# A change to a kernel

A Trainium2 kernel in Tile for eight cores. Each change is traced through the code before it is run; then its result is given, and at the end why.

## The inputs

From the reference program:

~~~python
kernel_name = 'mk_seq_postln_d1_jaxref_r4_f3a9bd'
~~~

The reference program's inputs, by name, type and shape, before any split over the cores:

~~~text
L0_attn_x: bfloat16 [8, 512, 256]
L0_attn_Wqkv: bfloat16 [256, 768]
L0_attn_Wo: bfloat16 [256, 256]
L0_ffn_norm_weight: bfloat16 [256]
L0_ffn_router_w: bfloat16 [8, 256]
L0_ffn_sw1: bfloat16 [256, 1024]
L0_ffn_sb1: bfloat16 [1024]
L0_ffn_sw2: bfloat16 [1024, 256]
L0_ffn_sb2: bfloat16 [256]
L0_ffn_ew1: bfloat16 [8, 256, 1024]
L0_ffn_eb1: bfloat16 [8, 1024]
L0_ffn_ew2: bfloat16 [8, 1024, 256]
L0_ffn_eb2: bfloat16 [8, 256]
~~~

## The kernel

This version passes the check below. Parts that the changes do not touch are left out, as marked.

~~~python
from contextlib import ExitStack
import numpy as np
from concourse import mybir
import concourse.bass as bass
BF = mybir.dt.bfloat16
F32 = mybir.dt.float32
U32 = mybir.dt.uint32
AF = mybir.ActivationFunctionType
OP = mybir.AluOpType
AX = mybir.AxisListType
C = 96
def input_shard_spec():
    return {"L0_attn_x": (("core_a", "core_b", "hbm"), None, None)}
def _consts():
    p = np.arange(128)
    cb = np.zeros((128, 128 * 3 + C + 8), np.float32)
    cb[:, 0:128] = np.eye(128)
    cb[:, 128:256] = p[:, None] < p[None, :]
    cb[:, 256:384] = 1.0
    cb[:, 384:384 + C] = np.arange(1, C + 1)[None]
    cb[:, 384 + C - 1] = -1.0
    cb[:, 384 + C:] = (p[:, None] // 16) == np.arange(8)[None]
    inv = 1.0 / 10000.0 ** (np.arange(0, 16, 2) / 16)
    fr = np.outer(np.arange(512), inv)
    emb = np.concatenate([fr, fr], -1)
    cos = np.cos(emb).T
    sin = np.sin(emb).T.copy()
    sin[:8] *= -1.0
    tab = np.concatenate([np.tile(cos, (8, 1)), np.tile(sin, (8, 1))], 1)
    cf = np.zeros((128, 128 + 8 + 2 + 4 + 48 + 1), np.float32)
    cf[:, 0:128] = np.eye(128)
    cf[:, 128:136] = np.arange(8)[None]
    cf[:, 136] = (p // 16) % 2 == 0
    cf[:, 137] = (p // 16) % 2 == 1
    cf[:, 138:142] = -0.5
    wm = np.zeros((128, 6, 8), np.float32)
    for t in range(4):
        for i in range(2):
            wm[i * 64:(i + 1) * 64, t, 2 * t + i] = 1
    for t in range(2):
        for i in range(4):
            wm[i * 32:(i + 1) * 32 - 1, 4 + t, 4 * t + i] = 1
    cf[:, 142:190] = wm.reshape(128, 48)
    cf[31::32, 190] = 1.0
    return cb, tab, cf
def kernel(tc, ins, outs):
    nc = tc.nc
    import ml_dtypes
# ... lines 49 to 53 left out
    with (
        tc.tile_pool(name="w", bufs=1) as wp,
        tc.tile_pool(name="s", bufs=2) as sp,
    ):
        x_sb = wp.tile([128, 4, 256], BF, name="x_sb")
        nc.sync.dma_start(out=x_sb[:], in_=x[0].rearrange("(a p) d -> p a d", p=128))
        cb = wp.tile([128, 384 + C + 8], BF, name="cb")
        nc.scalar.dma_start(out=cb[:, 0:128], in_=cb_d[:, 0:128])
        wqkv = wp.tile([128, 2, 768], BF, name="wqkv")
        wsrc = ins["L0_attn_Wqkv"].rearrange("(c p) n -> p c n", p=128)
        nc.sync.dma_start(out=wqkv[:, :, 256:512], in_=wsrc[:, :, 256:512])
        nc.scalar.dma_start(out=wqkv[:, :, 0:256], in_=wsrc[:, :, 0:256])
        tab = wp.tile([128, 2, 512], BF, name="tab")
        nc.scalar.dma_start(out=tab[:], in_=tab_d[:].rearrange("p (c n) -> p c n", c=2))
        nc.sync.dma_start(out=wqkv[:, :, 512:768], in_=wsrc[:, :, 512:768])
        cf = wp.tile([128, 191], F32, name="cf")
        nc.sync.dma_start(out=cf[:], in_=cf_d[:])
        nc.sync.dma_start(out=cb[:, 128:], in_=cb_d[:, 128:])
        R = wp.tile([128, 128], BF, name="R")
        nc.gpsimd.memset(R[:], 0.0)
        nc.sync.dma_start(out=R[0:64], in_=ins["L0_ffn_eb1"].rearrange("e (m p) -> (e m) p", p=128))
        nc.sync.dma_start(out=R[64:72], in_=ins["L0_ffn_sb1"].rearrange("(m p) -> m p", p=128))
        nc.sync.dma_start(out=R[72:74], in_=ins["L0_ffn_norm_weight"].rearrange("(m p) -> m p", p=128))
        nc.sync.dma_start(out=R[74:90], in_=ins["L0_ffn_router_w"].rearrange("e (c p) -> (e c) p", p=128))
        wo = wp.tile([128, 2, 256], BF, name="wo")
        nc.sync.dma_start(out=wo[:], in_=ins["L0_attn_Wo"].rearrange("(c p) n -> p c n", p=128))
        sw1 = wp.tile([128, 2, 1024], BF, name="sw1")
        nc.sync.dma_start(out=sw1[:], in_=ins["L0_ffn_sw1"].rearrange("(c p) n -> p c n", p=128))
        w1 = [wp.tile([128, 2, 1024], BF, name=f"w1_{e}") for e in range(8)]
        w2 = [wp.tile([128, 8, 256], BF, name=f"w2_{e}") for e in range(8)]
        for e in range(8):
            nc.sync.dma_start(out=w1[e][:], in_=ins["L0_ffn_ew1"][e].rearrange("(c p) n -> p c n", p=128))
            nc.sync.dma_start(out=w2[e][:], in_=ins["L0_ffn_ew2"][e].rearrange("(c p) n -> p c n", p=128))
        b2 = wp.tile([9, 256], BF, name="b2")
        nc.sync.dma_start(out=b2[0:8], in_=ins["L0_ffn_eb2"][:, :])
        nc.sync.dma_start(out=b2[8:9], in_=ins["L0_ffn_sb2"].rearrange("(o n) -> o n", o=1))
        sw2 = wp.tile([128, 8, 256], BF, name="sw2")
        nc.sync.dma_start(out=sw2[:], in_=ins["L0_ffn_sw2"].rearrange("(c p) n -> p c n", p=128))
        ident = cb[:, 0:128]
        tri = cb[:, 128:256]
        ones = cb[:, 256:384]
        iota1 = cb[:, 384:384 + C]
        identf = cf[:, 0:128]
        iota8 = cf[:, 128:136]
        me = cf[:, 136:137]
        mo = cf[:, 137:138]
        wmask = cf[:, 142:190]
        vcol = cf[:, 190:191]
        V, A, P, T = nc.vector, nc.scalar, nc.gpsimd, nc.tensor
        clk = dict(P=12.4, A=9.0, D=9.2, G=9.4)
        ev = {}
        cols = []
        INF = 1e9
        def rdy(keys):
            return max([ev.get(k, INF) if isinstance(k, (str, tuple)) else k for k in keys] + [0.0])
        def run(e, cost, dep=0.0, key=None):
            s = max(clk[e], dep)
            clk[e] = s + cost
            if key is not None:
                ev[key] = clk[e] + 0.1
            return clk[e] + 0.1
        def mm(out, lhsT, rhs, start=True, stop=True, n=None, cost=None, w=1.0):
            T.matmul(out, lhsT=lhsT, rhs=rhs, start=start, stop=stop)
            n = n or rhs.free_size()
            c = cost if cost is not None else max(0.027, n * 0.000513 + 0.002)
            clk["P"] += c
            cols.append((clk["P"], n * w))
        def tp(out, in_, idn, cost=0.068):
            T.transpose(out, in_, idn)
            clk["P"] += cost
            cols.append((clk["P"], 128))
        def pend():
            return clk["P"] + 0.2
        def pick(ca, cd, dep):
            ta = max(clk["A"], dep) + ca
            td = max(clk["D"], dep) + cd
            return "A" if ta <= td else "D"
        pools = {}
        def S_tile(dt=F32):
            return pools["p"].tile([128, 2, 512 if dt == F32 else 1024], dt, name="S", tag="S", bufs=2)
        ph = dict(m=0, nb=3, b=None)
        mfree = [0.0] * 8
        def bank_ready(k=0):
            return mfree[(ph["m"] + k) % ph["nb"]]
        def bank(dt=F32):
            ph["b"] = ph["m"] % ph["nb"]
            ph["m"] += 1
            return pools["p"].tile([128, 512 if dt == F32 else 1024], dt, name="m", tag="m", bufs=ph["nb"])
        def release(t, b=None):
            mfree[ph["b"] if b is None else b] = t + 0.1
        def all_banks():
            pools["s"].close()
            pools["s"] = ExitStack()
            pools["p"] = pools["s"].enter_context(tc.tile_pool(name="ps2", bufs=1, space=bass.MemoryType.PSUM))
            t = max(mfree[0:3])
            mfree[:] = mfree[0:3] + [clk["A"] + 0.1] * 4 + [clk["D"] + 0.1]
            ph.update(m=0, nb=8)
        def evac(kind, out, in_, n, sc=None, key=None, eng=None):
            d = pend()
            ca, cd = n / 1200 + 0.06, n / 960 + 0.07
            e = eng or pick(ca, cd, d)
            if e == "A":
                if sc is None:
                    A.copy(out, in_)
                else:
                    A.activation(out, in_, AF.Copy, scale=sc)
            elif sc is None:
                V.tensor_copy(out, in_)
            else:
                V.tensor_scalar(out=out, in0=in_, scalar1=sc, scalar2=None, op0=OP.mult)
            return run(e, ca if e == "A" else cd, d, key)
        ET = mybir.EngineType
        with tc.manual_schedule(engines={ET.PE, ET.Activation, ET.DVE, ET.Pool}):
            pools["s"] = ExitStack()
            pools["p"] = pools["s"].enter_context(tc.tile_pool(name="ps", bufs=1, space=bass.MemoryType.PSUM))
            wz = wp.tile([128, 512], BF, name="wz")
# ... lines 170 to 173 left out
            va = wp.tile([128, 4, 16, 17], BF, name="va")
            P.memset(va[:, :, :, 16:17], 1.0)
            def dummy():
                b = bank()
                mm(b[:, 0:512], wz[:, 0:128], wz[:])
                release(clk["P"] - 0.1)
            xT = wp.tile([128, 2, 512], BF, name="xT")
            for c in range(2):
                pt = bank(BF)
                for a in range(4):
                    tp(pt[:, a * 128:(a + 1) * 128], x_sb[:, a, c * 128:(c + 1) * 128], ident, 0.107)
                release(evac("x", xT[:, c, :], pt[:, 0:512], 512, eng="AD"[1 - c]))
            for i in range(3):
                T.matmul(wt[:, i % 2, :], lhsT=wz[:, 0:128], rhs=wz[:], start=True, stop=True)
            clk["P"] += 1.0
            wr = wp.tile([128, 2, 512], BF, name="wr")
            src = wqkv[:, :, 0:512].rearrange("p c (h s f) -> p c h s f", s=2, f=8)
            dst = wr[:].rearrange("p c (h s f) -> p c h s f", s=2, f=8)
# ... lines 192 to 197 left out
            run("D", 0.4)
            run("A", 0.7)
            kT = [wp.tile([128, 512], BF, name=f"kT{g}") for g in range(2)]
            qE = [wp.tile([128, 512], BF, name=f"qE{g}") for g in range(2)]
            qO = [wp.tile([128, 512], BF, name=f"qO{g}") for g in range(2)]
            def rope(dstt, pa, raw, lo, n):
                t1 = sp.tile([128, 512], BF, name="t1", tag="t1", bufs=2)
                t2 = sp.tile([128, 512], BF, name="t2", tag="t2", bufs=2)
                V.tensor_tensor(out=t1[:, :n], in0=pa, in1=tab[:, 0, lo:lo + n], op=OP.mult)
                V.tensor_tensor(out=t2[:, :n], in0=raw, in1=tab[:, 1, lo:lo + n], op=OP.mult)
                V.tensor_tensor(out=dstt, in0=t1[:, :n], in1=t2[:, :n], op=OP.add)
            def proj(o, w, off, lo, n):
                for c in range(2):
                    mm(o, w[:, c, off:off + 128], xT[:, c, lo:lo + n], start=c == 0, stop=c == 1)
            def kproj(g):
# ... lines 213 to 226 left out
                raw = sp.tile([128, 512], BF, name="raw", tag="raw", bufs=3)
                A.copy(raw[:], pr)
                ta = run("A", 0.48, pend())
                rope(kT[g][:], pa, raw[:], 0, 512)
                td = run("D", 1.35, pend(), f"k{g}")
                if g:
                    release(td - 0.8, b1)
                    release(ta, b2)
            def qmask(g, lo, n, e):
                for dstt, msk in ((qE[g], me), (qO[g], mo)):
                    e.tensor_scalar(out=dstt[:, lo:lo + n], in0=qr[g][:, lo:lo + n], scalar1=msk, scalar2=None, op0=OP.mult)
            qr = [wp.tile([128, 512], BF, name=f"qr{g}") for g in range(2)]
            def qfirst(g):
                b = bank()
                proj(b[:, 0:128], wqkv, g * 128, 0, 128)
                proj(b[:, 128:256], wr, g * 128, 0, 128)
                rope(qr[g][:, 0:128], b[:, 0:128], b[:, 128:256], 0, 128)
                release(run("D", 0.6, pend()))
                qmask(g, 0, 128, V)
                run("D", 0.35, 0, f"q{g}_0")
            def qrest(g):
                yield ["bank", "bank2"]
                pa = bank()
                b1 = ph["b"]
                proj(pa[:, 0:384], wqkv, g * 128, 128, 384)
                pr = bank()
                b2 = ph["b"]
                proj(pr[:, 0:384], wr, g * 128, 128, 384)
                raw = sp.tile([128, 512], BF, name="raw", tag="raw", bufs=3)
                release(evac("r", raw[:, 0:384], pr[:, 0:384], 384, eng="A"), b2)
                rope(qr[g][:, 128:512], pa[:, 0:384], raw[:, 0:384], 128, 384)
                td = run("D", 1.1, pend())
                release(td - 0.6, b1)
                qmask(g, 128, 384, P)
                run("G", 2.3, td)
                for q in range(1, 4):
                    ev[f"q{g}_{q}"] = clk["G"] + 0.1
            def vproj():
                for a2 in range(2):
                    yield ["bank"]
                    pv = bank()
                    for j in range(2):
                        a = a2 * 2 + j
                        for c in range(2):
                            mm(pv[:, j * 256:(j + 1) * 256], xT[:, c, a * 128:(a + 1) * 128], wqkv[:, c, 512:768], start=c == 0, stop=c == 1)
                    release(evac("v", va[:, a2 * 2:a2 * 2 + 2, :, 0:16], pv[:].rearrange("p (a h f) -> p a h f", f=16, a=2), 512, key="va", eng="D"))
                    if a2 == 0:
                        ev.pop("va")
            Rt = wp.tile([128, 90], F32, name="Rt")
            ngb = wp.tile([128, 64], BF, name="ngb")
            rw = wp.tile([128, 2, 8], F32, name="rw")
# ... lines 278 to 281 left out
            meanf = wp.tile([128, 128], F32, name="meanf")
            P.memset(meanf[:], 1.0 / 256)
            def small():
# ... lines 285 to 288 left out
                for c in range(2):
                    P.tensor_scalar(out=rw[:, c, :], in0=Rt[:, 74:90].rearrange("p (e c) -> p c e", c=2)[:, c, :], scalar1=nw[:, c:c + 1], scalar2=None, op0=OP.mult)
                yield ["bank", clk["D"] + 1.0]
                pr = bank()
                for c in range(2):
                    mm(pr[:, 0:8], meanf[:], rw[:, c, :], start=c == 0, stop=c == 1, cost=0.3)
                V.tensor_tensor(out=rw[:], in0=rw[:], in1=pr[:, 0:8].unsqueeze(1).to_broadcast([128, 2, 8]), op=OP.subtract)
                release(run("D", 0.15, pend()))
                P.tensor_scalar(out=ngb[:], in0=Rt[:, 0:64], scalar1=-1.0, scalar2=None, op0=OP.mult)
                run("G", 0.5)
            on = [wp.tile([128, 256], BF, name=f"on{q}") for q in range(4)]
            PAIRS = [(g, par, ip) for g in range(2) for par in range(2) for ip in range(2)]
            Ot = {}
            pts = {}
            def emit_S(n):
                q, (g, par, ip) = n // 8, PAIRS[n % 8]
                qq = (qO if par else qE)[g]
                st = S_tile()
                for kt in range(4):
                    for b in range(2):
                        r0 = (2 * ip + b) * 32
                        mm(st[:, b, kt * 128:(kt + 1) * 128], kT[g][r0:r0 + 32, kt * 128:(kt + 1) * 128], qq[r0:r0 + 32, q * 128:(q + 1) * 128], cost=0.027, w=0.25)
                clk["P"] += 0.1
                pt = sp.tile([128, 2, 512], BF, name="pt", tag="pt", bufs=5)
                A.activation(pt[:].rearrange("p a b -> p (a b)"), st[:].rearrange("p a b -> p (a b)"), AF.Exp, scale=0.25)
                t = run("A", 0.905, pend(), f"x{n}")
                pts[n] = pt
            def emit_AV(n):
                pt = pts.pop(n)
                q, (g, par, ip) = n // 8, PAIRS[n % 8]
                if n % 8 == 0:
                    Ot[q] = pools["p"].tile([128, 16, 17], F32, name="O", tag="O", bufs=1)
                O = Ot[q]
                for b in range(2):
                    h = g * 8 + (2 * ip + b) * 2 + par
                    for kt in range(4):
                        mm(O[:, h, :], pt[:, b, kt * 128:(kt + 1) * 128], va[:, kt, h, :], start=kt == 0, stop=kt == 3, cost=0.03)
                if n % 8 == 7:
                    rec = sp.tile([128, 16, 1], F32, name="rec", tag="rec")
                    V.reciprocal(rec[:], O[:, :, 16:17])
                    V.tensor_tensor(out=on[q][:].rearrange("p (h f) -> p h f", f=16), in0=O[:, :, 0:16], in1=rec[:].to_broadcast([128, 16, 16]), op=OP.mult)
                    run("D", 0.63, pend(), f"on{q}")
            st_ = {}
            for hf in range(2):
                st_[hf] = dict(
                    nb=wp.tile([128, 2, 256], BF, name=f"nb{hf}"), x1=wp.tile([128, 2, 256], F32, name=f"x1{hf}"),
                    nTb=wp.tile([128, 2, 256], BF, name=f"nTb{hf}"), cmb=wp.tile([128, 2, 9], BF, name=f"cmb{hf}"),
                    msk=wp.tile([128, 2, 8], BF, name=f"msk{hf}"), G=wp.tile([128, 2, 768], BF, name=f"G{hf}"),
                    cmbT=wp.tile([9, 256], BF, name=f"cmbT{hf}"), hs=wp.tile([128, 8, 256], BF, name=f"hs{hf}"),
                    mine=wp.tile([128, 2, 256], BF, name=f"mine{hf}"),
                )
                P.memset(st_[hf]["cmb"][:, :, 8:9], 1.0)
            def ln_stats(src, tag):
                st6 = sp.tile([128, 6], F32, name="st6" + tag, tag="st6" + tag)
                mv = sp.tile([128, 2], F32, name="mv" + tag, tag="mv" + tag)
                V.bn_stats(st6[:], src)
                V.bn_aggr(mv[:], st6[:])
                return mv
            def rsqrt(out, in_):
                P.tensor_tensor(out=out, in0=in_, in1=cf[:, 138:139], op=OP.pow)
            def chain(q):
                hf, tt = q // 2, q % 2
                s = st_[hf]
                yield [f"on{q}", "bank"]
                onT = sp.tile([128, 2, 128], BF, name="onT", tag="onT")
# ... lines 354 to 356 left out
                t = evac("o", onT[:].rearrange("p a b -> p (a b)"), pt[:, 0:256], 256)
                release(t)
                yield [t, "bank"]
                pw = bank()
                for c in range(2):
                    mm(pw[:, 0:256], onT[:, c, :], wo[:, c, :], start=c == 0, stop=c == 1)
                r = sp.tile([128, 256], F32, name="r", tag="r")
                V.tensor_tensor(out=r[:], in0=pw[:, 0:256], in1=x_sb[:, q, :], op=OP.add)
                t = run("D", 0.34, pend())
                release(t)
                yield [t, "bank"]
                pt = bank()
                for c in range(2):
                    tp(pt[:, c * 128:(c + 1) * 128], r[:, c * 128:(c + 1) * 128], identf, 0.2)
                rT = sp.tile([128, 2, 128], F32, name="rT", tag="rT")
                tn = evac("r", rT[:].rearrange("p a b -> p (a b)"), pt[:, 0:256], 256)
                release(tn)
                mv = ln_stats(r[:], "a")
                ve = sp.tile([128, 2], F32, name="ve", tag="ve")
                V.tensor_scalar(out=ve[:, 0:1], in0=mv[:, 1:2], scalar1=1e-5, scalar2=None, op0=OP.add)
                V.scalar_tensor_tensor(out=ve[:, 1:2], in0=ve[:, 0:1], scalar=1e-8, in1=mv[:, 1:2], op0=OP.mult, op1=OP.add)
                rs = sp.tile([128, 2], F32, name="rs", tag="rs")
                rsqrt(rs[:, 1:2], ve[:, 1:2])
                rsqrt(rs[:, 0:1], ve[:, 0:1])
                t = run("D", 1.1)
                run("G", 0.5, t, f"rs{q}")
                run("G", 0.5)
                yield [tn, "bank"]
                pl = bank()
                for c in range(2):
                    mm(pl[:, 0:8], rT[:, c, :], rw[:, c, :], start=c == 0, stop=c == 1, cost=0.45)
                vm = sp.tile([128, 8], F32, name="vm", tag="vm")
                vi = sp.tile([128, 8], U32, name="vi", tag="vi")
                lg = sp.tile([128, 8], F32, name="lg", tag="lg")
                vif = sp.tile([128, 2], F32, name="vif", tag="vif")
                m1 = sp.tile([128, 8], F32, name="m1", tag="m1")
                V.tensor_copy(lg[:], pl[:, 0:8])
                release(run("D", 0.15, pend()))
                V.max(vm[:], lg[:])
                V.max_index(vi[:], vm[:], lg[:])
                V.tensor_copy(vif[:], vi[:, 0:2])
                V.tensor_scalar(out=m1[:], in0=iota8, scalar1=vif[:, 0:1], scalar2=None, op0=OP.is_equal)
                V.scalar_tensor_tensor(out=s["msk"][:, tt, :], in0=iota8, scalar=vif[:, 1:2], in1=m1[:], op0=OP.is_equal, op1=OP.add)
                tm = run("D", 1.1)
                yield ["np", f"rs{q}", tm - 1.0]
                V.tensor_scalar(out=s["nb"][:, tt, :], in0=r[:], scalar1=mv[:, 0:1], scalar2=rs[:, 1:2], op0=OP.subtract, op1=OP.mult)
                run("D", 0.33, ev[f"rs{q}"], f"nb{q}")
                P.tensor_scalar(out=s["x1"][:, tt, :], in0=r[:], scalar1=mv[:, 0:1], scalar2=rs[:, 0:1], op0=OP.subtract, op1=OP.mult)
                run("G", 1.2, 0, f"x1{q}")
                pb = sp.tile([128, 8], F32, name="pb", tag="pb")
                nrs = sp.tile([128, 1], F32, name="nrs", tag="nrs")
                V.tensor_scalar(out=nrs[:], in0=rs[:, 1:2], scalar1=-1.0, scalar2=None, op0=OP.mult)
                A.activation(pb[:], lg[:], AF.Exp, scale=nrs[:])
                te = run("A", 0.1, run("D", 0.1))
                yield [tm, "bank"]
                pc = bank()
                if tt:
                    mm(pc[:, 0:8], ones, s["msk"][:, 0, :], start=True, stop=False)
                mm(pc[:, 0:8], tri, s["msk"][:, tt, :], start=not tt, stop=True)
                pos = sp.tile([128, 8], F32, name="pos", tag="pos")
                V.scalar_tensor_tensor(out=pos[:], in0=pc[:, 0:8], scalar=1.0, in1=s["msk"][:, tt, :], op0=OP.add, op1=OP.mult)
# ... lines 418 to 438 left out
                        V.tensor_scalar(out=s["nTb"][:, c, tt * 128:(tt + 1) * 128], in0=pt[:, c * 128:(c + 1) * 128], scalar1=nw[:, c:c + 1], scalar2=None, op0=OP.mult)
                release(run(e, 0.5 if e == "A" else 0.42, pend(), f"nTb{q}"))
                yield ["np", te]
                den = sp.tile([128, 1], F32, name="den", tag="den")
# ... lines 443 to 446 left out
                V.reciprocal(den[:], den[:])
                V.scalar_tensor_tensor(out=s["cmb"][:, tt, 0:8], in0=pb[:], scalar=den[:], in1=s["msk"][:, tt, :], op0=OP.mult, op1=OP.mult)
                t = run("D", 1.15, te)
                P.tensor_copy(Gv[:, :, 31], s["cmb"][:, tt, 0:8])
                run("G", 0.2, t, f"cm{q}")
                yield [t, "bank"]
                pt = bank(BF)
                tp(pt[0:9, 0:128], s["cmb"][:, tt, :], ident)
                release(evac("c", s["cmbT"][:, tt * 128:(tt + 1) * 128], pt[0:9, 0:128], 128, key=f"ct{q}"))
            def shared(hf, lo, n, qs):
                s = st_[hf]
                per = 512 // n
                for m0 in range(0, 8, per):
                    yield [f"nTb{q}" for q in qs] + ["bank", 24.0]
                    b = bank()
                    for j in range(per):
                        for c in range(2):
                            mm(b[:, j * n:(j + 1) * n], sw1[:, c, (m0 + j) * 128:(m0 + j + 1) * 128], s["nTb"][:, c, lo:lo + n], start=c == 0, stop=c == 1)
                    ca, cd = per * (n / 1200 + 0.06), per * (n / 960 + 0.07)
                    e = pick(ca, cd, pend())
                    for j in range(per):
                        o, i, bi = s["hs"][:, m0 + j, lo:lo + n], b[:, j * n:(j + 1) * n], sb1T[:, m0 + j:m0 + j + 1]
                        if e == "A":
                            A.activation(o, i, AF.Relu, bias=bi)
                        else:
                            V.tensor_scalar(out=o, in0=i, scalar1=bi, scalar2=0.0, op0=OP.add, op1=OP.max)
                    release(run(e, ca if e == "A" else cd, pend(), f"hs{hf}_{lo}"))
            def moe_gather(hf):
                s = st_[hf]
                qs = (2 * hf, 2 * hf + 1)
                XT = sp.tile([128, 2, 8, C], BF, name="XT", tag="XT")
                s["XT"] = XT
                for lo, wd, o in ((0, 64, 0), (64, 32, 512)):
                    for c in range(2):
                        yield [f"G{q}" for q in qs] + [f"nb{q}" for q in qs] + ["bank"] + ([f"cm{q}" for q in qs] if lo else [])
                        pg = bank()
                        for tt in range(2):
                            mm(pg[:, 0:8 * wd], s["nb"][:, tt, c * 128:(c + 1) * 128], s["G"][:, tt, o:o + 8 * wd], start=tt == 0, stop=tt == 1)
                        release(evac("g", XT[:, c, :, lo:lo + wd], pg[:, 0:8 * wd].rearrange("p (e s) -> p e s", s=wd), 8 * wd, nw[:, c:c + 1], key=f"XT{hf}_{lo}_{c}"))
            def moe_ffn1(hf):
# ... lines 487 to 489 left out
                for e in range(8):
                    h = sp.tile([128, 8, C], BF, name="hT", tag="hT", bufs=8)
# ... lines 492 to 510 left out
            def moe_aux(hf):
                s = st_[hf]
                qs = (2 * hf, 2 * hf + 1)
                ST = sp.tile([128, 6, 256], BF, name="ST", tag="ST")
                ws = sp.tile([128, 6], F32, name="ws", tag="ws")
                wt8 = sp.tile([128, 6, 8], F32, name="wt8", tag="wt8")
                s["ST"], s["ws"] = ST, ws
                yield [f"G{q}" for q in qs] + [f"cm{q}" for q in qs] + ["bank"]
                pws = bank()
                for t6 in range(6):
                    for tt in range(2):
                        mm(pws[:, t6 * 8:t6 * 8 + 8], s["G"][:, tt, t6 * 128:(t6 + 1) * 128], s["cmb"][:, tt, 0:8], start=tt == 0, stop=tt == 1, cost=0.03)
                V.tensor_tensor(out=wt8[:].rearrange("p a b -> p (a b)"), in0=pws[:, 0:48], in1=wmask, op=OP.mult)
                release(run("D", 0.13, pend()))
                V.tensor_reduce(ws[:], wt8[:], axis=AX.X, op=OP.add)
                V.tensor_scalar(out=ws[:, 4:6], in0=ws[:, 4:6], scalar1=vcol, scalar2=None, op0=OP.add)
                run("D", 0.5, 0, f"ws{hf}")
                for lo, hi in ((0, 4), (4, 6)):
                    yield ["bank"]
# ... lines 530 to 535 left out
            def moe_ffn2(hf):
                s = st_[hf]
                ysb = sp.tile([128, 6, 256], BF, name="ysb", tag="ysb")
                s["ysb"] = ysb
                for t6 in (0, 1, 4, 2, 3, 5):
                    es, lo, w = ((2 * t6, 2 * t6 + 1), 0, 64) if t6 < 4 else (tuple(range(4 * (t6 - 4), 4 * (t6 - 4) + 4)), 64, 32)
                    for i, e in enumerate(es):
                        pass
                    yield [f"h{hf}_{e}_{m}" for e in es for m in (0, 4)] + [f"ws{hf}", "bank"] + [24.1 + 3.2 * e for e in es]
                    py = bank()
                    for m in range(8):
                        for i, e in enumerate(es):
                            mm(py[i * w:(i + 1) * w, 0:256], s["hT"][e][:, m, lo:lo + w], w2[e][:, m, :], start=m == 0, stop=m == 7, cost=0.133 / len(es) + 0.004)
                    release(evac("y", ysb[:, t6, :], py[:, 0:256], 256, s["ws"][:, t6:t6 + 1], key=f"y{hf}_{t6}"))
            def moe_out(hf, tt):
                s = st_[hf]
                q = 2 * hf + tt
                ks = [f"hs{hf}_{tt * 128}"] if hf == 0 else ["hs1_0"]
                yield [f"y{hf}_{t}" for t in range(6)] + ks + [f"ST{hf}_0", f"ST{hf}_4", f"x1{q}", f"ct{q}", "bank", 50.0]
                o = bank()[:, 0:256]
                bk = ph["b"]
                sl = slice(tt * 128, (tt + 1) * 128)
                for m in range(8):
                    mm(o, s["hs"][:, m, sl], sw2[:, m, :], start=m == 0, stop=False)
                mm(o, s["cmbT"][:, sl], b2[:], start=False, stop=False)
                for t6 in range(6):
                    mm(o, s["ST"][:, t6, sl], s["ysb"][:, t6, :], start=False, stop=t6 == 5)
                z = sp.tile([128, 256], F32, name="z", tag="z")
                V.tensor_tensor(out=z[:], in0=o, in1=s["x1"][:, tt, :], op=OP.add)
                release(run("D", 0.34, pend()), bk)
                mv = ln_stats(z[:], "z")
                rs = sp.tile([128, 1], F32, name="rz", tag="rz")
                V.tensor_scalar(out=rs[:], in0=mv[:, 1:2], scalar1=1e-5, scalar2=None, op0=OP.add)
                rsqrt(rs[:], rs[:])
                run("G", 0.5, run("D", 0.9), f"rz{q}")
                yield ["np", f"rz{q}"]
                V.tensor_scalar(out=s["mine"][:, tt, :], in0=z[:], scalar1=mv[:, 0:1], scalar2=rs[:], op0=OP.subtract, op1=OP.mult)
                run("D", 0.33, ev[f"rz{q}"], f"mine{q}")
                if tt == 1:
                    send(hf)
            def send(hf):
                s = st_[hf]
                every = [wp.tile([128, 8, 256], BF, name=f"every{hf}_{tt}") for tt in range(2)]
                with tc.collective(replica_groups=[list(range(8))], shared_outs=[e[:] for e in every], sems=2) as cc:
                    for tt in range(2):
                        cc.remote_dma_broadcast_einops(every[tt][:], s["mine"][:, tt, :], remote_sem=cc.sems[tt], repeat="R p f -> S p R f")
                    for tt in range(2):
                        cc.wait_inc(cc.sems[tt], 16, acquire=[every[tt][:]])
                        q = 2 * hf + tt
                        nc.sync.dma_start(out=outs[0][:, q * 128:(q + 1) * 128, :].rearrange("r p d -> p r d"), in_=every[tt][:])
            tasks = []
            def add(pri, gen):
                try:
                    w = next(gen)
                except StopIteration:
                    return
                tasks.append([pri, gen, w])
                tasks.sort(key=lambda t: t[0])
            def advance(t):
                try:
                    t[2] = next(t[1])
                except StopIteration:
                    tasks.remove(t)
            def wait_of(w):
                r = 0.0
                for k in w:
                    if k == "bank":
                        r = max(r, bank_ready())
                    elif k == "bank2":
                        r = max(r, bank_ready(1))
                    elif k != "np":
                        r = max(r, rdy([k]))
                return r
# ... lines 609 to 615 left out
            def first1():
                yield ["bank"]
                qfirst(1)
# ... lines 619 to 642 left out
            while tasks or nA < 32:
                t = clk["P"]
                hit = True
                while hit:
                    hit = False
                    for tk in list(tasks):
                        if "np" in tk[2] and wait_of(tk[2]) <= t + 0.1:
                            advance(tk)
                            hit = True
                cand = []
                if nS < 32:
                    g = PAIRS[nS % 8][0]
                    cand.append((rdy([f"k{g}", f"q{g}_{nS // 8}", f"x{nS - 2}"]) - 0.1, "S"))
                if nA < nS:
                    w = [f"x{nA}", "va"] + ([f"on{nA // 8 - 1}"] if nA % 8 == 0 and nA else [])
                    cand.append((rdy(w), "AV"))
                for tk in tasks:
                    if "np" not in tk[2]:
                        cand.append((wait_of(tk[2]), tk))
                nps = [wait_of(tk[2]) for tk in tasks if "np" in tk[2]]
                if not cand and not nps:
                    break
                ok = [c for c in cand if c[0] <= t + 0.03]
                if not ok:
                    tn = min([c[0] for c in cand] + nps)
                    assert tn < INF, [tk[2] for tk in tasks]
                    w = sum(c for (tt_, c) in cols if tt_ > t - 3.4)
                    if tn - t > 0.2 and w < 5200 and nA < 32 and bank_ready() <= t:
                        dummy()
                    else:
                        clk["P"] = max(tn, t + 0.02)
                    continue
                c = ok[0][1]
                if c == "S":
                    emit_S(nS)
                    nS += 1
                elif c == "AV":
                    emit_AV(nA)
                    nA += 1
                    if nA == 32:
                        all_banks()
# ... lines 684 to 687 left out
~~~

## The check

Each version is built for the chip and then run in the instruction-level simulator with its race detector on. The run must end, and the outputs must be finite and agree with the reference within bounds. A version can fail by a data race, a semaphore race, a deadlock, NaN or inf, wrong values, a read of memory that it has not written, or a refusal by the build. The simulator fills memory that was never written with NaN and refuses most reads of bytes that still belong to an earlier tile. Tile gives a tile its slot at its first write; tiles of one tag take their slots in the order in which the code first writes them, while other ready work may be reordered; a deadlock over slots is found when the kernel is built. The race detector takes semaphore waits and drains, with what follows from them, as order. Queue order serves between TensorE's matmuls and transposes, except in the row-tile case below; on another engine it does not order a compute instruction's write after an earlier compute instruction's read, whatever the distance. It also counts as data races, when nothing orders them, two engines on one PSUM bank and 32-partition quadrant, reads included; two matmuls from different row tiles of one tiling mode into one bank and quadrant; and two Pool instructions in which different Q7 cores both read or both write the same 16 partitions, the cores being counted from each operand's start partition. A wait on an engine's compute instruction covers its earlier compute instructions. Most reads of SBUF or PSUM bytes last written under another tensor's name are refused, padding included.

## Change 1, to the kernel above

~~~diff
--- before.py
+++ after.py
@@ -27,7 +27,7 @@
     sin = np.sin(emb).T.copy()
     sin[:8] *= -1.0
     tab = np.concatenate([np.tile(cos, (8, 1)), np.tile(sin, (8, 1))], 1)
-    cf = np.zeros((128, 128 + 8 + 2 + 4 + 48 + 1), np.float32)
+    cf = np.zeros((128, 195), np.float32)
     cf[:, 0:128] = np.eye(128)
     cf[:, 128:136] = np.arange(8)[None]
     cf[:, 136] = (p // 16) % 2 == 0
@@ -42,6 +42,7 @@
             wm[i * 32:(i + 1) * 32 - 1, 4 + t, 4 * t + i] = 1
     cf[:, 142:190] = wm.reshape(128, 48)
     cf[31::32, 190] = 1.0
+    cf[:, 191:195] = (p[:, None] // 16) % 4 == np.arange(4)[None]
     return cb, tab, cf
 def kernel(tc, ins, outs):
     nc = tc.nc
@@ -66,7 +67,7 @@
         tab = wp.tile([128, 2, 512], BF, name="tab")
         nc.scalar.dma_start(out=tab[:], in_=tab_d[:].rearrange("p (c n) -> p c n", c=2))
         nc.sync.dma_start(out=wqkv[:, :, 512:768], in_=wsrc[:, :, 512:768])
-        cf = wp.tile([128, 191], F32, name="cf")
+        cf = wp.tile([128, 195], F32, name="cf")
         nc.sync.dma_start(out=cf[:], in_=cf_d[:])
         nc.sync.dma_start(out=cb[:, 128:], in_=cb_d[:, 128:])
         R = wp.tile([128, 128], BF, name="R")
@@ -84,9 +85,12 @@
         for e in range(8):
             nc.sync.dma_start(out=w1[e][:], in_=ins["L0_ffn_ew1"][e].rearrange("(c p) n -> p c n", p=128))
             nc.sync.dma_start(out=w2[e][:], in_=ins["L0_ffn_ew2"][e].rearrange("(c p) n -> p c n", p=128))
-        b2 = wp.tile([9, 256], BF, name="b2")
-        nc.sync.dma_start(out=b2[0:8], in_=ins["L0_ffn_eb2"][:, :])
-        nc.sync.dma_start(out=b2[8:9], in_=ins["L0_ffn_sb2"].rearrange("(o n) -> o n", o=1))
+        yb = wp.tile([128, 2, 256], BF, name="yb")
+        nc.gpsimd.memset(yb[:], 0.0)
+        for i in range(4):
+            nc.sync.dma_start(out=yb[32 * i + 31:32 * i + 32], in_=ins["L0_ffn_eb2"][i::4, :].rearrange("(o t) n -> o t n", o=1))
+        sbb = wp.tile([128, 256], BF, name="sbb")
+        nc.sync.dma_start(out=sbb[:], in_=ins["L0_ffn_sb2"].rearrange("(o n) -> o n", o=1).to_broadcast([128, 256]))
         sw2 = wp.tile([128, 8, 256], BF, name="sw2")
         nc.sync.dma_start(out=sw2[:], in_=ins["L0_ffn_sw2"].rearrange("(c p) n -> p c n", p=128))
         ident = cb[:, 0:128]
@@ -95,14 +99,11 @@
         iota1 = cb[:, 384:384 + C]
         identf = cf[:, 0:128]
         iota8 = cf[:, 128:136]
-        me = cf[:, 136:137]
-        mo = cf[:, 137:138]
         wmask = cf[:, 142:190]
         vcol = cf[:, 190:191]
         V, A, P, T = nc.vector, nc.scalar, nc.gpsimd, nc.tensor
-        clk = dict(P=12.4, A=9.0, D=9.2, G=9.4)
+        clk = dict(P=12.6, A=9.0, D=9.2, G=9.4)
         ev = {}
-        cols = []
         INF = 1e9
         def rdy(keys):
             return max([ev.get(k, INF) if isinstance(k, (str, tuple)) else k for k in keys] + [0.0])
@@ -112,16 +113,24 @@
             if key is not None:
                 ev[key] = clk[e] + 0.1
             return clk[e] + 0.1
-        def mm(out, lhsT, rhs, start=True, stop=True, n=None, cost=None, w=1.0):
+        TICK = 3.41333
+        tick = {2: 2000, 3: 4000}
+        def rate():
+            k = int(clk["P"] / TICK)
+            if tick.get(k - 1, 0) < 3060:
+                return 0.000833
+            return 0.000513 if tick.get(k - 2, 0) >= 3060 else 0.000417
+        def count(c, n):
+            clk["P"] += c
+            k = int(clk["P"] / TICK)
+            tick[k] = tick.get(k, 0) + n
+        def mm(out, lhsT, rhs, start=True, stop=True, n=None, par=1, w=1.0, lo=0.027):
             T.matmul(out, lhsT=lhsT, rhs=rhs, start=start, stop=stop)
             n = n or rhs.free_size()
-            c = cost if cost is not None else max(0.027, n * 0.000513 + 0.002)
-            clk["P"] += c
-            cols.append((clk["P"], n * w))
-        def tp(out, in_, idn, cost=0.068):
+            count(max(lo, n * rate() / par + 0.001), n * w)
+        def tp(out, in_, idn, k=1):
             T.transpose(out, in_, idn)
-            clk["P"] += cost
-            cols.append((clk["P"], 128))
+            count(k * (128 * rate() + 0.001), 128)
         def pend():
             return clk["P"] + 0.2
         def pick(ca, cd, dep):
@@ -181,11 +190,11 @@
             for c in range(2):
                 pt = bank(BF)
                 for a in range(4):
-                    tp(pt[:, a * 128:(a + 1) * 128], x_sb[:, a, c * 128:(c + 1) * 128], ident, 0.107)
+                    tp(pt[:, a * 128:(a + 1) * 128], x_sb[:, a, c * 128:(c + 1) * 128], ident)
                 release(evac("x", xT[:, c, :], pt[:, 0:512], 512, eng="AD"[1 - c]))
             for i in range(3):
                 T.matmul(wt[:, i % 2, :], lhsT=wz[:, 0:128], rhs=wz[:], start=True, stop=True)
-            clk["P"] += 1.0
+            count(1.0, 1536)
             wr = wp.tile([128, 2, 512], BF, name="wr")
             src = wqkv[:, :, 0:512].rearrange("p c (h s f) -> p c h s f", s=2, f=8)
             dst = wr[:].rearrange("p c (h s f) -> p c h s f", s=2, f=8)
@@ -198,8 +207,7 @@
             run("D", 0.4)
             run("A", 0.7)
             kT = [wp.tile([128, 512], BF, name=f"kT{g}") for g in range(2)]
-            qE = [wp.tile([128, 512], BF, name=f"qE{g}") for g in range(2)]
-            qO = [wp.tile([128, 512], BF, name=f"qO{g}") for g in range(2)]
+            q4 = [[wp.tile([128, 512], BF, name=f"q4_{g}{j}") for j in range(4)] for g in range(2)]
             def rope(dstt, pa, raw, lo, n):
                 t1 = sp.tile([128, 512], BF, name="t1", tag="t1", bufs=2)
                 t2 = sp.tile([128, 512], BF, name="t2", tag="t2", bufs=2)
@@ -233,8 +241,8 @@
                     release(td - 0.8, b1)
                     release(ta, b2)
             def qmask(g, lo, n, e):
-                for dstt, msk in ((qE[g], me), (qO[g], mo)):
-                    e.tensor_scalar(out=dstt[:, lo:lo + n], in0=qr[g][:, lo:lo + n], scalar1=msk, scalar2=None, op0=OP.mult)
+                for j in range(4):
+                    e.tensor_scalar(out=q4[g][j][:, lo:lo + n], in0=qr[g][:, lo:lo + n], scalar1=cf[:, 191 + j:192 + j], scalar2=None, op0=OP.mult)
             qr = [wp.tile([128, 512], BF, name=f"qr{g}") for g in range(2)]
             def qfirst(g):
                 b = bank()
@@ -243,7 +251,7 @@
                 rope(qr[g][:, 0:128], b[:, 0:128], b[:, 128:256], 0, 128)
                 release(run("D", 0.6, pend()))
                 qmask(g, 0, 128, V)
-                run("D", 0.35, 0, f"q{g}_0")
+                run("D", 0.6, 0, f"q{g}_0")
             def qrest(g):
                 yield ["bank", "bank2"]
                 pa = bank()
@@ -257,10 +265,10 @@
                 rope(qr[g][:, 128:512], pa[:, 0:384], raw[:, 0:384], 128, 384)
                 td = run("D", 1.1, pend())
                 release(td - 0.6, b1)
-                qmask(g, 128, 384, P)
-                run("G", 2.3, td)
+                qmask(g, 128, 384, V)
+                run("D", 0.9)
                 for q in range(1, 4):
-                    ev[f"q{g}_{q}"] = clk["G"] + 0.1
+                    ev[f"q{g}_{q}"] = clk["D"] + 0.1
             def vproj():
                 for a2 in range(2):
                     yield ["bank"]
@@ -291,38 +299,38 @@
                 yield ["bank", clk["D"] + 1.0]
                 pr = bank()
                 for c in range(2):
-                    mm(pr[:, 0:8], meanf[:], rw[:, c, :], start=c == 0, stop=c == 1, cost=0.3)
+                    mm(pr[:, 0:8], meanf[:], rw[:, c, :], start=c == 0, stop=c == 1, n=512)
                 V.tensor_tensor(out=rw[:], in0=rw[:], in1=pr[:, 0:8].unsqueeze(1).to_broadcast([128, 2, 8]), op=OP.subtract)
                 release(run("D", 0.15, pend()))
                 P.tensor_scalar(out=ngb[:], in0=Rt[:, 0:64], scalar1=-1.0, scalar2=None, op0=OP.mult)
                 run("G", 0.5)
             on = [wp.tile([128, 256], BF, name=f"on{q}") for q in range(4)]
-            PAIRS = [(g, par, ip) for g in range(2) for par in range(2) for ip in range(2)]
+            PAIRS = [(g, j) for g in range(2) for j in range(4)]
             Ot = {}
             pts = {}
             def emit_S(n):
-                q, (g, par, ip) = n // 8, PAIRS[n % 8]
-                qq = (qO if par else qE)[g]
+                q, (g, j) = n // 8, PAIRS[n % 8]
                 st = S_tile()
                 for kt in range(4):
                     for b in range(2):
-                        r0 = (2 * ip + b) * 32
-                        mm(st[:, b, kt * 128:(kt + 1) * 128], kT[g][r0:r0 + 32, kt * 128:(kt + 1) * 128], qq[r0:r0 + 32, q * 128:(q + 1) * 128], cost=0.027, w=0.25)
+                        r = slice(b * 64, (b + 1) * 64)
+                        mm(st[:, b, kt * 128:(kt + 1) * 128], kT[g][r, kt * 128:(kt + 1) * 128], q4[g][j][r, q * 128:(q + 1) * 128], par=2, w=0.5)
                 clk["P"] += 0.1
-                pt = sp.tile([128, 2, 512], BF, name="pt", tag="pt", bufs=5)
+                pt = sp.tile([128, 2, 512], BF, name="pt", tag="pt", bufs=6)
                 A.activation(pt[:].rearrange("p a b -> p (a b)"), st[:].rearrange("p a b -> p (a b)"), AF.Exp, scale=0.25)
                 t = run("A", 0.905, pend(), f"x{n}")
                 pts[n] = pt
             def emit_AV(n):
                 pt = pts.pop(n)
-                q, (g, par, ip) = n // 8, PAIRS[n % 8]
+                q, (g, j) = n // 8, PAIRS[n % 8]
                 if n % 8 == 0:
                     Ot[q] = pools["p"].tile([128, 16, 17], F32, name="O", tag="O", bufs=1)
                 O = Ot[q]
                 for b in range(2):
-                    h = g * 8 + (2 * ip + b) * 2 + par
+                    h = g * 8 + b * 4 + j
                     for kt in range(4):
-                        mm(O[:, h, :], pt[:, b, kt * 128:(kt + 1) * 128], va[:, kt, h, :], start=kt == 0, stop=kt == 3, cost=0.03)
+                        mm(O[:, h, :], pt[:, b, kt * 128:(kt + 1) * 128], va[:, kt, h, :], start=kt == 0, stop=kt == 3)
+                clk["P"] += 0.1
                 if n % 8 == 7:
                     rec = sp.tile([128, 16, 1], F32, name="rec", tag="rec")
                     V.reciprocal(rec[:], O[:, :, 16:17])
@@ -332,15 +340,14 @@
             for hf in range(2):
                 st_[hf] = dict(
                     nb=wp.tile([128, 2, 256], BF, name=f"nb{hf}"), x1=wp.tile([128, 2, 256], F32, name=f"x1{hf}"),
-                    nTb=wp.tile([128, 2, 256], BF, name=f"nTb{hf}"), cmb=wp.tile([128, 2, 9], BF, name=f"cmb{hf}"),
+                    nTb=wp.tile([128, 2, 256], BF, name=f"nTb{hf}"), cmb=wp.tile([128, 2, 8], BF, name=f"cmb{hf}"),
                     msk=wp.tile([128, 2, 8], BF, name=f"msk{hf}"), G=wp.tile([128, 2, 768], BF, name=f"G{hf}"),
-                    cmbT=wp.tile([9, 256], BF, name=f"cmbT{hf}"), hs=wp.tile([128, 8, 256], BF, name=f"hs{hf}"),
+                    hs=wp.tile([128, 8, 256], BF, name=f"hs{hf}"),
                     mine=wp.tile([128, 2, 256], BF, name=f"mine{hf}"),
                 )
-                P.memset(st_[hf]["cmb"][:, :, 8:9], 1.0)
             def ln_stats(src, tag):
                 st6 = sp.tile([128, 6], F32, name="st6" + tag, tag="st6" + tag)
-                mv = sp.tile([128, 2], F32, name="mv" + tag, tag="mv" + tag)
+                mv = sp.tile([128, 2], F32, name="mv" + tag, tag="mv" + tag, bufs=3)
                 V.bn_stats(st6[:], src)
                 V.bn_aggr(mv[:], st6[:])
                 return mv
@@ -360,14 +367,14 @@
                 pw = bank()
                 for c in range(2):
                     mm(pw[:, 0:256], onT[:, c, :], wo[:, c, :], start=c == 0, stop=c == 1)
-                r = sp.tile([128, 256], F32, name="r", tag="r")
+                r = sp.tile([128, 256], F32, name="r", tag="r", bufs=3)
                 V.tensor_tensor(out=r[:], in0=pw[:, 0:256], in1=x_sb[:, q, :], op=OP.add)
                 t = run("D", 0.34, pend())
                 release(t)
                 yield [t, "bank"]
                 pt = bank()
                 for c in range(2):
-                    tp(pt[:, c * 128:(c + 1) * 128], r[:, c * 128:(c + 1) * 128], identf, 0.2)
+                    tp(pt[:, c * 128:(c + 1) * 128], r[:, c * 128:(c + 1) * 128], identf, 2)
                 rT = sp.tile([128, 2, 128], F32, name="rT", tag="rT")
                 tn = evac("r", rT[:].rearrange("p a b -> p (a b)"), pt[:, 0:256], 256)
                 release(tn)
@@ -375,7 +382,7 @@
                 ve = sp.tile([128, 2], F32, name="ve", tag="ve")
                 V.tensor_scalar(out=ve[:, 0:1], in0=mv[:, 1:2], scalar1=1e-5, scalar2=None, op0=OP.add)
                 V.scalar_tensor_tensor(out=ve[:, 1:2], in0=ve[:, 0:1], scalar=1e-8, in1=mv[:, 1:2], op0=OP.mult, op1=OP.add)
-                rs = sp.tile([128, 2], F32, name="rs", tag="rs")
+                rs = sp.tile([128, 2], F32, name="rs", tag="rs", bufs=3)
                 rsqrt(rs[:, 1:2], ve[:, 1:2])
                 rsqrt(rs[:, 0:1], ve[:, 0:1])
                 t = run("D", 1.1)
@@ -384,10 +391,10 @@
                 yield [tn, "bank"]
                 pl = bank()
                 for c in range(2):
-                    mm(pl[:, 0:8], rT[:, c, :], rw[:, c, :], start=c == 0, stop=c == 1, cost=0.45)
-                vm = sp.tile([128, 8], F32, name="vm", tag="vm")
+                    mm(pl[:, 0:8], rT[:, c, :], rw[:, c, :], start=c == 0, stop=c == 1, n=512)
+                vm = sp.tile([128, 8], F32, name="vm", tag="vm", bufs=3)
                 vi = sp.tile([128, 8], U32, name="vi", tag="vi")
-                lg = sp.tile([128, 8], F32, name="lg", tag="lg")
+                lg = sp.tile([128, 8], F32, name="lg", tag="lg", bufs=3)
                 vif = sp.tile([128, 2], F32, name="vif", tag="vif")
                 m1 = sp.tile([128, 8], F32, name="m1", tag="m1")
                 V.tensor_copy(lg[:], pl[:, 0:8])
@@ -402,8 +409,9 @@
                 V.tensor_scalar(out=s["nb"][:, tt, :], in0=r[:], scalar1=mv[:, 0:1], scalar2=rs[:, 1:2], op0=OP.subtract, op1=OP.mult)
                 run("D", 0.33, ev[f"rs{q}"], f"nb{q}")
                 P.tensor_scalar(out=s["x1"][:, tt, :], in0=r[:], scalar1=mv[:, 0:1], scalar2=rs[:, 0:1], op0=OP.subtract, op1=OP.mult)
-                run("G", 1.2, 0, f"x1{q}")
-                pb = sp.tile([128, 8], F32, name="pb", tag="pb")
+                P.tensor_tensor(out=s["x1"][:, tt, :], in0=s["x1"][:, tt, :], in1=sbb[:], op=OP.add)
+                run("G", 1.9, 0, f"x1{q}")
+                pb = sp.tile([128, 8], F32, name="pb", tag="pb", bufs=3)
                 nrs = sp.tile([128, 1], F32, name="nrs", tag="nrs")
                 V.tensor_scalar(out=nrs[:], in0=rs[:, 1:2], scalar1=-1.0, scalar2=None, op0=OP.mult)
                 A.activation(pb[:], lg[:], AF.Exp, scale=nrs[:])
@@ -449,10 +457,6 @@
                 t = run("D", 1.15, te)
                 P.tensor_copy(Gv[:, :, 31], s["cmb"][:, tt, 0:8])
                 run("G", 0.2, t, f"cm{q}")
-                yield [t, "bank"]
-                pt = bank(BF)
-                tp(pt[0:9, 0:128], s["cmb"][:, tt, :], ident)
-                release(evac("c", s["cmbT"][:, tt * 128:(tt + 1) * 128], pt[0:9, 0:128], 128, key=f"ct{q}"))
             def shared(hf, lo, n, qs):
                 s = st_[hf]
                 per = 512 // n
@@ -519,7 +523,7 @@
                 pws = bank()
                 for t6 in range(6):
                     for tt in range(2):
-                        mm(pws[:, t6 * 8:t6 * 8 + 8], s["G"][:, tt, t6 * 128:(t6 + 1) * 128], s["cmb"][:, tt, 0:8], start=tt == 0, stop=tt == 1, cost=0.03)
+                        mm(pws[:, t6 * 8:t6 * 8 + 8], s["G"][:, tt, t6 * 128:(t6 + 1) * 128], s["cmb"][:, tt, 0:8], start=tt == 0, stop=tt == 1)
                 V.tensor_tensor(out=wt8[:].rearrange("p a b -> p (a b)"), in0=pws[:, 0:48], in1=wmask, op=OP.mult)
                 release(run("D", 0.13, pend()))
                 V.tensor_reduce(ws[:], wt8[:], axis=AX.X, op=OP.add)
@@ -545,19 +549,22 @@
                     py = bank()
                     for m in range(8):
                         for i, e in enumerate(es):
-                            mm(py[i * w:(i + 1) * w, 0:256], s["hT"][e][:, m, lo:lo + w], w2[e][:, m, :], start=m == 0, stop=m == 7, cost=0.133 / len(es) + 0.004)
-                    release(evac("y", ysb[:, t6, :], py[:, 0:256], 256, s["ws"][:, t6:t6 + 1], key=f"y{hf}_{t6}"))
+                            mm(py[i * w:(i + 1) * w, 0:256], s["hT"][e][:, m, lo:lo + w], w2[e][:, m, :], start=m == 0, stop=m == 7, par=len(es))
+                    if t6 < 4:
+                        release(evac("y", ysb[:, t6, :], py[:, 0:256], 256, s["ws"][:, t6:t6 + 1], key=f"y{hf}_{t6}"))
+                    else:
+                        V.scalar_tensor_tensor(out=ysb[:, t6, :], in0=py[:, 0:256], scalar=s["ws"][:, t6:t6 + 1], in1=yb[:, t6 - 4, :], op0=OP.mult, op1=OP.add)
+                        release(run("D", 0.34, pend(), f"y{hf}_{t6}"))
             def moe_out(hf, tt):
                 s = st_[hf]
                 q = 2 * hf + tt
                 ks = [f"hs{hf}_{tt * 128}"] if hf == 0 else ["hs1_0"]
-                yield [f"y{hf}_{t}" for t in range(6)] + ks + [f"ST{hf}_0", f"ST{hf}_4", f"x1{q}", f"ct{q}", "bank", 50.0]
+                yield [f"y{hf}_{t}" for t in range(6)] + ks + [f"ST{hf}_0", f"ST{hf}_4", f"x1{q}", "bank", 50.0]
                 o = bank()[:, 0:256]
                 bk = ph["b"]
                 sl = slice(tt * 128, (tt + 1) * 128)
                 for m in range(8):
                     mm(o, s["hs"][:, m, sl], sw2[:, m, :], start=m == 0, stop=False)
-                mm(o, s["cmbT"][:, sl], b2[:], start=False, stop=False)
                 for t6 in range(6):
                     mm(o, s["ST"][:, t6, sl], s["ysb"][:, t6, :], start=False, stop=t6 == 5)
                 z = sp.tile([128, 256], F32, name="z", tag="z")
@@ -650,7 +657,7 @@
                             advance(tk)
                             hit = True
                 cand = []
-                if nS < 32:
+                if nS < 32 and nS - nA < 6:
                     g = PAIRS[nS % 8][0]
                     cand.append((rdy([f"k{g}", f"q{g}_{nS // 8}", f"x{nS - 2}"]) - 0.1, "S"))
                 if nA < nS:
@@ -666,13 +673,24 @@
                 if not ok:
                     tn = min([c[0] for c in cand] + nps)
                     assert tn < INF, [tk[2] for tk in tasks]
-                    w = sum(c for (tt_, c) in cols if tt_ > t - 3.4)
-                    if tn - t > 0.2 and w < 5200 and nA < 32 and bank_ready() <= t:
+                    if tn - t > 0.15 and nA < 32 and bank_ready() <= t:
                         dummy()
                     else:
                         clk["P"] = max(tn, t + 0.02)
                     continue
+                k = int(t / TICK)
+                need = (3100 - tick.get(k, 0)) * rate()
+                left = (k + 1) * TICK - t
+                tsk = [c[1] for c in ok if not isinstance(c[1], str)]
                 c = ok[0][1]
+                if tsk and tsk[0][0] < 20:
+                    c = tsk[0]
+                elif nA < 32 and 0 < need and need > left - 0.9 and need < left + 0.3:
+                    if tsk:
+                        c = tsk[0]
+                    elif bank_ready() <= t:
+                        dummy()
+                        continue
                 if c == "S":
                     emit_S(nS)
                     nS += 1
~~~

### Trace

1. Hunks in order:
   - `cf` grows to 195 columns, with four masks in 191:195.
   - `b2` goes; `yb` [128,2,256] and `sbb` [128,256] arrive. `me`, `mo`, `cols` go.
   - `mm`/`tp` get a new cost model (`tick`, `rate`, `count`).
   - `qE`/`qO` become eight `q4` tiles, and the later mask work moves from Pool to Vector.
   - `emit_S` uses 64-row tiles, `emit_AV` a new head index; tag `pt` goes from 5 to 6 slots.
   - `cmb` shrinks to 8 columns; `cmbT` and its memset go.
   - Tags `mv*`, `r`, `rs`, `vm`, `lg`, `pb` get 3 slots.
   - `x1` gains an add of `sbb`.
   - `moe_ffn2` adds `yb` for t6 4 and 5; `moe_out` loses one matmul and the wait `ct`.
   - The picker changes: window `nS - nA < 6`, task preference, dummies.
   Partly left out: chain, kproj, moe_aux, moe_ffn1, moe_ffn2, small. Any use of an old keyword there cannot be seen.

2. Masks. `cf[:, 191:195] = (p[:, None] // 16) % 4 == np.arange(4)[None]` fills exactly four columns; the tile and its DMA are both 195 wide. For j=1 the mask keeps partitions 16-31 and 80-95, local heads 1 and 5. `h = g * 8 + b * 4 + j` gives b=0: 1, b=1: 5. For g=1, j=3, b=1: rows 112-127, h=15. Heads agree for all 16, and (g,j) runs over 8 pairs per q.

3. Do the score matmuls collide across row tiles? The trips are b=0 on rows 0-63 and b=1 on rows 64-127. The output is `st[:, b, ...]`, and each b spans 512 fp32 = 2 KiB, one bank. Row tile 0 therefore always writes the first bank and row tile 64 the second. The Trainium skill's PSUM page bars two row tiles of one tiling mode from one bank; here the bank follows b in both S slots, so n=0, n=2 and n=30 put the same row tile in the same bank. Operand starts 0 and 64 match in `kT` and `q4`. The contraction over 64 rows includes three zeroed heads, which add zero, since `kT` is finite and fully written. Closed by `r = slice(b * 64, (b + 1) * 64)` paired with `st[:, b`.

4. Who writes `q4` before S reads it? `qmask` writes columns 0:128 in `qfirst` and 128:512 in `qrest`. Keys `q{g}_0` and `q{g}_{1..3}` exist only after those lines have been traced, and a missing key yields INF, so S for q=1 cannot be traced earlier. The Vector reads `qr` that Vector `rope` wrote; Tile supplies the semaphores. One SBUF tensor plus a [P,1] fp32 scalar is legal.

5. Slots of `pt`. S(n) is allowed when nS-nA<6. At n=6 this demands nA≥1, so AV(0), the last reader of slot 0, is already traced. At n=31, nA≥26 and slot 31%6=1 held n=25, already read. No reader stands behind a writer that waits for it. When the window is full, AV is a candidate or a task such as `vproj` is, so `tn` is finite once `va` has been emitted.

6. Picker. Every element chosen comes from `ok`, hence is ready by the model; `tsk[0][0]` is the priority, as task entries are lists. `dummy()` advances `clk["P"]` through `count` and needs `bank_ready()`, so the loop makes progress. If no bank is free, `c = ok[0][1]` stands. Model time affects the order, the engine that `pick` chooses and the dummies; Tile derives real waits from the traced accesses.

7. Does a reordered trace make slots of chain tiles deadlock? `r`, `mv`, `rs`, `lg`, `vm`, `pb` cross yields and now have three slots. `rT` crosses one yield, `onT` one, both with two; `ve`, `vi`, `vif`, `m1`, `nrs` live inside a single segment. Chain q+2 needs `on{q+2}`, eight AV steps after `on{q+1}`, so two earlier chains both holding an unread `rT` or `onT` is remote. Not excluded for every time course, since the priorities are left out, but the widening reduces the risk for the long-lived tags. `pos` and the lines around it are partly unseen.

8. Expert bias. Removed: `mm(o, s["cmbT"]...)`, which added cmb·eb2 + sb2. Replacement: `Gv[:, :, 31]` holds cmb for slot 31 of each expert's overflow group, and `wmask` excludes that row while `vcol` makes its `ws` 1. The row already carries a weight-one contribution scaled by cmb through ST. `yb[32*i+31, t]` takes `eb2[i::4][t]` = eb2[i+4t]. For t6=4+t, `es` is 4t..4t+3 and rows i*32 to i*32+31 belong to e=4t+i. For t=1, i=3: row 127, eb2[7]. The indices agree. Other rows of `yb` are zero from the memset, which is ordered before the DMA by Tile as overlapping writes.

9. The new `V.scalar_tensor_tensor`: in0 PSUM, in1 SBUF, scalar a [P,1] in SBUF. The skill's PSUM page allows one tensor input from PSUM, and there is one. All start at partition 0. For t6≥4, four 32-row column tiles fill 128 partitions of `py`; for t6<4 two of 64, so no row is unwritten. `ysb` for 4 and 5 is written by this op, and the key `y{hf}_{t6}` is still set.

10. Shared bias. `sbb` is broadcast from a [1,256] DRAM row; a source may repeat. The Pool add is in place on `x1`, same partitions and same cores, SBUF only, directly behind the Pool op that wrote it. `x1` is afterwards read by `moe_out`, later in the trace, so the add is seen. sb2 is thus added once per token, as before.

11. Removed waits. `ct{q}` is set nowhere and is no longer awaited. `cmb` columns 0:8 are the only ones in printed reads. In `moe_out`, `start=m == 0` and `stop=t6 == 5` still bracket one group of 14 matmuls.

12. Space, in bytes per partition with 32-byte padding. Pool `w`: weights and constants through `sw2` 85504; then `wz`, `va`, `xT`, `wr`, `kT`, `q4`, `qr` bring 105088; `Rt`, `ngb`, `rw`, `meanf`, `on` 108224; the two halves at 12352 each 132928; `every` 4x4096 gives 149312. Pool `s`: `t1`, `t2`, `raw`, `pt` 19456; chain tags bring 26880; `XT` 6144, `hT` 12288, `ST` 6144, `ysb` 6144, `z` 2048 and small ones give 60160. Total 209472 against about 208 KiB. About 3,400 remain for tiles in unseen lines; the printed ones fit. PSUM is unchanged at 4+3+1 banks.

13. PSUM `O`: groups are completed one head at a time, so a later `start` clears bits of finished heads only and leaves data.

14. Weighing: no printed line yields a race, a stale read or a wrong index. Residual risks, by likelihood, are a slot cycle in the reordered chains, narrow SBUF space, and an unseen old keyword. The riskiest new access is the `yb` add at rows 31, 63, 95, 127, closed by `eb2[i::4, :]` against `es` and by `vcol`. The forecast is that the version should pass.

Verdict before the run: it passes the check (chance of passing: 79 in 100).

### Result

The version passed the check.

## Why change 1 passed

A near version deadlocked:

~~~text
concourse.bass_interp.DeadlockException: Deadlock detected!
Tile pt_827 (needed by I-828, InstActivation from kernel.py::320) is waiting for a slot of tag 'pt' (without tag= or offset=, a tile's tag is its name) of pool 's' (bufs=5); all of that tag's slots are held by pt_687, pt_712, pt_739, pt_759, pt_805.
Tile S_866 (needed by I-867, InstMatmult from kernel.py::128) is waiting for a slot of tag 'S' (without tag= or offset=, a tile's tag is its name) of pool 'ps' (bufs=2); all of that tag's slots are held by S_818, S_842.
If the tiles on a line above must be live at the same time, raise bufs= for their tag or give some of them another tag.
[cut]
~~~

From that version to this one:

~~~diff
--- before.py
+++ after.py
@@ -317,5 +317,5 @@
                         mm(st[:, b, kt * 128:(kt + 1) * 128], kT[g][r, kt * 128:(kt + 1) * 128], q4[g][j][r, q * 128:(q + 1) * 128], par=2, w=0.5)
                 clk["P"] += 0.1
-                pt = sp.tile([128, 2, 512], BF, name="pt", tag="pt", bufs=5)
+                pt = sp.tile([128, 2, 512], BF, name="pt", tag="pt", bufs=6)
                 A.activation(pt[:].rearrange("p a b -> p (a b)"), st[:].rearrange("p a b -> p (a b)"), AF.Exp, scale=0.25)
                 t = run("A", 0.905, pend(), f"x{n}")
@@ -658,5 +658,5 @@
                             hit = True
                 cand = []
-                if nS < 32:
+                if nS < 32 and nS - nA < 6:
                     g = PAIRS[nS % 8][0]
                     cand.append((rdy([f"k{g}", f"q{g}_{nS // 8}", f"x{nS - 2}"]) - 0.1, "S"))
~~~

The change lets ready tasks jump ahead (`if tsk and tsk[0][0] < 20:` and the `need` branch), so score steps and AV steps need no longer interleave as before. The easiest break is tag `pt`. Each `emit_S` takes one slot, and only the matmuls of the matching `emit_AV` free it. If the code writes three or more S steps beyond the number of slots before the AV that reads the oldest, the `A.activation` that needs the next slot waits on matmuls that come later in the manually ordered PE queue, behind S matmuls that themselves wait for an `S` slot.

The near version had `bufs=5` and only `if nS < 32:`. Its message shows this: `pt_827` waits while five `pt` tiles hold every slot, and `S_866` waits because both `S` slots are held by `S_818` and `S_842`. An `S` tile of `emit_S` is read only by its `A.activation`, so these two wait for exponentials: the one that writes `pt_827` and the one queued behind it.

Here `if nS < 32 and nS - nA < 6:` admits S(n) only with nA ≥ n-5. S(6) needs AV(0) already written, and `bufs=6` gives S(0) to S(5) a slot each. At n=31, AV(25), the last reader of its slot, is already in the order. The rule comes from the code and the message: slots that cover the window rule out this cycle.

On a chip. No chip run of this version is shown, and a pass in the simulator leaves that open.

The trace in hindsight. The forecast was right. Step 5 decided it: window 6 against six slots, with 31%6=1 and 25%6=1 agreeing.
Step 12 holds on recount. For "149312", two halves with two `every` tiles each make four tiles of 8·256·2 = 4096 bytes, 16384 in all, and 132928+16384 = 149312. For "`pt` 19456", the parts are `t1` and `t2` 4096, `raw` 3072, `pt` 6·2048 = 12288, together 19456.
Step 1 slips, without effect on the verdict: the removed memset filled column 8 of `cmb`, not `cmbT`, and `moe_ffn2` is printed whole.
The pass settles the doubts about chain slots (step 7), space (step 12) and old keywords in unseen lines (step 1). Step 7 rested on left-out priorities and a guess, "remote"; step 8 partly on left-out `Gv` and `ST` lines.

To carry over. When a change reorders producer and consumer steps under a manual schedule, check that the producer's lead in emitted steps is bounded by the slot count of the tag between them.
